# Embedding lookups, pairwise dot-product interactions and a three-layer MLP

A Trainium2 kernel in raw Bass, and a series of changes to it. Each change is traced through the code, then its result is given.

Seven tables are looked up by one-hot matmuls over a ring of three slots of `want`, `table`, `part` and `hot`; the other nineteen are gathered by indirect DMA into the two halves of `emb` and transposed in six groups per tile. The transposed features go to `xt`, from which the tensor engine computes Gram banks, spreads their columns, forms the pair rows in `zt` and runs the three layers. `steps` fixes one order of work, and the tensor, vector and scalar engines each walk that list and run their share. The bank ring `work_ps` is released by the copy counts in `s_wv` and `s_wa`, and the two `tr_ps` banks by the copy count in `s_tra`. The sync engine loads tables and weights, and each refill of a ring slot waits for the readers of that slot.

## The inputs

The reference program's inputs, by name, type and shape:

~~~text
r_dense_features: float32 [512, 128]
ids: int32 [512, 26]
tbl_0: float32 [1000, 128]
tbl_1: float32 [1250, 128]
tbl_2: float32 [125000, 128]
tbl_3: float32 [1250, 128]
tbl_4: float32 [1250, 128]
tbl_5: float32 [1000, 128]
tbl_6: float32 [12500, 128]
tbl_7: float32 [1250, 128]
tbl_8: float32 [12500, 128]
tbl_9: float32 [12500, 128]
tbl_10: float32 [12500, 128]
tbl_11: float32 [1000, 128]
tbl_12: float32 [1250, 128]
tbl_13: float32 [1250, 128]
tbl_14: float32 [1250, 128]
tbl_15: float32 [12500, 128]
tbl_16: float32 [1000, 128]
tbl_17: float32 [1000, 128]
tbl_18: float32 [1250, 128]
tbl_19: float32 [1000, 128]
tbl_20: float32 [1000, 128]
tbl_21: float32 [1000, 128]
tbl_22: float32 [1250, 128]
tbl_23: float32 [12500, 128]
tbl_24: float32 [12500, 128]
tbl_25: float32 [1000, 128]
W_top1: float32 [607, 512]
b_top1: float32 [512]
W_top2: float32 [512, 256]
b_top2: float32 [256]
W_top3: float32 [256, 1]
~~~

## The kernel

This version passes the check below.

~~~python
from contextlib import ExitStack
import concourse.bass as bass
from concourse import mybir
F32 = mybir.dt.float32
F32R = mybir.dt.float32r
I32 = mybir.dt.int32
ALU = mybir.AluOpType
ACT = mybir.ActivationFunctionType
P = 128
LOOKUP = [0, 16, 17, 19, 20, 21, 25]
ACT_CHUNKS = 1
BANK = 512
SLOTS = 32
PACK = P // SLOTS
NCH = 3
WARM = 14
def chunk_blocks(n_features):
    blocks, at = [], 0
    for c in range(0, n_features - 1, NCH):
        blocks.append((c, c + 1, at, n_features - 1 - c))
        at += n_features - 1 - c
    return blocks, at
def gather_groups(n_tables):
    groups = []
    for f in range(n_tables):
        if f in LOOKUP:
            continue
        if groups and groups[-1][-1] == f - 1 and len(groups[-1]) < BANK // P:
            groups[-1].append(f)
        else:
            groups.append([f])
    return sorted(groups, key=lambda g: -len(g))
def steps(tiles, groups, lookups, gram_banks, spread_banks):
    order = []
    for o in range(lookups):
        order.append(("lookup", 0, o))
        if o == 0:
            order.append(("inputs", 0, 0))
        if 1 <= o <= groups:
            order.append(("group", 0, o - 1))
    order += [("group", 0, g) for g in range(lookups - 1, groups)]
    for t in range(tiles):
        last = t == tiles - 1
        if t and not last:
            order += [("layer2", t - 1, m) for m in range(2)]
        order += [("gram", t, q) for q in range(gram_banks // 2)]
        if t and not last:
            order.append(("layer3", t - 1, 0))
        order += [("gram", t, q) for q in range(gram_banks // 2, gram_banks)]
        if not last:
            order.append(("dense", t, 0))
        order += [("spread", t, b) for b in range(spread_banks)]
        if not last:
            order += [("group", t + 1, 0), ("group", t + 1, 1)]
        order += [("pairs", t, h) for h in range(2)]
        if not last:
            order.append(("group", t + 1, 2))
        order += [("layer1", t, h) for h in range(2)]
        if t + 1 < tiles - 1:
            order += [("group", t + 1, g) for g in range(3, groups)]
        elif not last:
            order += [("group", t + 1, g) for g in range(3, groups - 2)]
            order += [("layer2", t, m) for m in range(2)] + [("group", t + 1, groups - 2)]
            order += [("layer3", t, 0), ("dense", t + 1, 0), ("group", t + 1, groups - 1)]
    order += [("layer2", tiles - 1, m) for m in range(2)] + [("layer3", tiles - 1, 0)]
    return order
def build(nc, dense, ids, lookup_ids, tables, W1, W1_pairs, b1, W2, b2, W3, out):
    B, D = dense.shape
    NF = len(tables)
    N = NF + 1
    TILES = B // P
    PACKS = P // PACK
    PAIRS = N * (N - 1) // 2
    BLOCKS, CH = chunk_blocks(N)
    H1, H2 = W1.shape[1], W2.shape[1]
    K1, K2 = H1 // P, H2 // P
    GROUPS = gather_groups(NF)
    NG = len(GROUPS)
    GATHERED = [f for g in GROUPS for f in g]
    COL = {f: i for i, f in enumerate(GATHERED)}
    NL = len(LOOKUP)
    ROWS = tables[LOOKUP[0]].shape[0]
    RCH = -(-ROWS // P)
    VCH = RCH - ACT_CHUNKS
    RP = ROWS // RCH
    WORK = 4
    RING = 3
    CBANK = BANK // P
    GB = PACKS // CBANK
    BANKS_OF_BLOCKS = [[0, 7], [1, 6], [2, 5, 8], [3, 4]]
    STEPS = steps(TILES, NG, NL, GB, len(BANKS_OF_BLOCKS))
    COPIED_BY = {"gram": ["VA"] * GB, "spread": ["V", "A"] * 2, "pairs": ["V", "A"], "layer2": ["V", "A"],
                 "layer3": ["A"]}
    work = [(what, t, i) for what, t, i in STEPS if what in COPIED_BY]
    NC = K1 + K2 + K2
    assert N % NCH == 0 and CH <= P and K1 == 4 and RP * RCH == ROWS and PACKS == SLOTS and K2 == 2
    with ExitStack() as ctx:
        def sb(name, shape, dt):
            return ctx.enter_context(nc.sbuf_tensor(name, shape, dt))
        def banks(name, n):
            return [ctx.enter_context(nc.psum_tensor(f"{name}{i}", [P, BANK], F32)) for i in range(n)]
        def sem(name):
            return ctx.enter_context(nc.semaphore(name))
        ident = sb("ident", [P, P], F32)
        idx = sb("idx", [P, TILES, NF], I32)
        emb = sb("emb", [P, 2, len(GATHERED), D], F32)
        dense_sb = sb("dense_sb", [P, TILES, D], F32)
        xt = sb("xt", [P, B, SLOTS], F32)
        dense_t = sb("dense_t", [P, B], F32)
        minus_row_i = sb("minus_row_i", [P, RCH], I32)
        minus_row = sb("minus_row", [P, RCH], F32)
        apart = sb("apart", [RP, B], F32)
        want = sb("want", [RP, RING, B], I32)
        table = sb("table", [RP, RING, RCH * D], F32)
        part = [sb(f"part{k}", [RP, RING, RCH * D], F32R) for k in range(2)]
        hot = sb("hot", [RP, RING, RCH, B], F32R)
        gram = sb("gram", [P, N, PACKS], F32)
        z = sb("z", [NCH * PACKS, PACK, CH], F32)
        zt = sb("zt", [CH, NCH, P], F32)
        w1a = sb("w1a", [P, H1], F32)
        w1z = sb("w1z", [CH, NCH, H1], F32)
        w1d = sb("w1d", [P, H1], F32)
        w2 = sb("w2", [P, K1, H2], F32)
        small = sb("small", [NC, P], F32)
        cols = sb("cols", [P, NC], F32)
        h1 = sb("h1", [P, K1, P], F32)
        h2 = sb("h2", [P, K2, P], F32)
        y = sb("y", [1, B], F32)
        tr_ps = banks("tr_ps", 2)
        work_ps = banks("work_ps", WORK)
        mm_ps = banks("mm_ps", 2)
        b1_col, b2_col, w3_col = cols[:, 0:K1], cols[:, K1:K1 + K2], cols[:, K1 + K2:NC]
        s_idx = sem("s_idx")
        s_dense = sem("s_dense")
        s_small = sem("s_small")
        s_w1 = sem("s_w1")
        s_w1z = sem("s_w1z")
        s_w2 = sem("s_w2")
        s_out = sem("s_out")
        s_want = [sem(f"s_want{o}") for o in range(NL)]
        s_table = [sem(f"s_table{o}") for o in range(NL)]
        s_emb = [[sem(f"s_emb{t}_{g}") for g in range(NG)] for t in range(TILES)]
        s_zero = sem("s_zero")
        s_ident = sem("s_ident")
        s_iota = sem("s_iota")
        s_pad = sem("s_pad")
        s_rowid = sem("s_rowid")
        s_part0 = sem("s_part0")
        s_part1 = sem("s_part1")
        s_hot = sem("s_hot")
        s_hot_act = sem("s_hot_act")
        s_apart = sem("s_apart")
        s_w1sum = sem("s_w1sum")
        s_zero_col = sem("s_zero_col")
        s_look = sem("s_look")
        s_lcopy = sem("s_lcopy")
        s_tr = sem("s_tr")
        s_tra = sem("s_tra")
        s_work = sem("s_work")
        s_wv = sem("s_wv")
        s_wa = sem("s_wa")
        s_l1 = sem("s_l1")
        s_h1v = sem("s_h1v")
        s_h1a = sem("s_h1a")
        FIRST = 2
        def tr_use(t, g):
            return FIRST + t * NG + g
        def use(what, t, i):
            return work.index((what, t, i))
        def work_bank(what, t, i):
            return work_ps[use(what, t, i) % WORK]
        def copies(engine, u):
            return sum(engine in COPIED_BY[what][i] for what, _, i in work[:u + 1])
        def layer1_ps(m):
            return mm_ps[m // (K1 // 2)][:, m % (K1 // 2) * P:(m % (K1 // 2) + 1) * P]
        def gram_to_sb(copy, t, q, j):
            quad = slice(j * SLOTS, (j + 1) * SLOTS)
            src = work_bank("gram", t, q)[quad, :].rearrange("p (i n) -> p i n", i=CBANK)
            return copy(gram[quad, 0:N - 1, q * CBANK:(q + 1) * CBANK].rearrange("p c i -> p i c"),
                        src[:, :, j * (N - 1):(j + 1) * (N - 1)])
        def columns_to_z(copy, t, b):
            for i, block in enumerate(BANKS_OF_BLOCKS[b]):
                _, r, at, n = BLOCKS[block]
                src = work_bank("spread", t, b)[0:NCH * PACKS, i * P:(i + 1) * P].rearrange("p (j r) -> p j r", j=PACK)
                last = copy(z[:, :, at:at + n], src[:, :, r:r + n])
            return last
        def pairs_to_zt(copy, t, h):
            n = PACK // 2
            src = work_bank("pairs", t, h)[0:CH, 0:n * NCH * PACKS]
            return copy(zt[:].rearrange("p k (q j) -> p j k q", j=PACK)[:, h * n:(h + 1) * n],
                        src.rearrange("p (j k q) -> p j k q", j=n, k=NCH))
        block = ctx.enter_context(nc.Block())
        @block.sync
        def _(sp):
            sp.dma_start(idx[:], ids.rearrange("(t p) f -> p t f", p=P)).then_inc(s_idx, 16)
            full = RP // 16 * 16
            def load_table(o):
                if o >= RING:
                    sp.wait_ge(s_part1, o - RING + 1)
                    sp.wait_ge(s_hot_act, (o - RING + 1) * ACT_CHUNKS)
                sp.dma_start(want[:, o % RING, :], lookup_ids[o].partition_broadcast(RP)).then_inc(s_want[o], 16)
                rows = tables[LOOKUP[o]].rearrange("(p c) d -> p (c d)", c=RCH)
                sp.dma_start(table[0:full, o % RING, :], rows[0:full]).then_inc(s_table[o], 16)
                sp.dma_start(table[full:RP, o % RING, :], rows[full:RP]).then_inc(s_table[o], 16)
            load_table(0)
            sp.dma_start(dense_sb[:], dense.rearrange("(t p) d -> p t d", p=P)).then_inc(s_dense, 16)
            sp.dma_start(small[0:K1, :], b1.rearrange("(k p) -> k p", p=P)).then_inc(s_small, 16)
            sp.dma_start(small[K1:K1 + K2, :], b2.rearrange("(k p) -> k p", p=P)).then_inc(s_small, 16)
            sp.dma_start(small[K1 + K2:NC, :], W3.rearrange("(k p) o -> k (p o)", p=P)).then_inc(s_small, 16)
            for o in range(1, RING + 1):
                load_table(o)
            sp.dma_start(w1a[:], W1[0:D, :]).then_inc(s_w1, 16)
            sp.dma_start(w1d[:], W1[D + PAIRS:2 * D + PAIRS, :]).then_inc(s_w1, 16)
            sp.dma_start(w1z[:], W1_pairs.rearrange("k p n -> p k n")).then_inc(s_w1z, 16)
            sp.dma_start(w2[:], W2.rearrange("(k p) n -> p k n", p=P)).then_inc(s_w2, 16)
            for o in range(RING + 1, NL):
                load_table(o)
            sp.wait_ge(s_wa, copies("A", len(work) - 1))
            sp.dma_start(out.rearrange("b o -> o b"), y[:]).then_inc(s_out, 16)
            sp.wait_ge(s_out, 16)
        @block.gpsimd
        def _(pool):
            nc.gpsimd.memset(ident[:], 0.0).then_inc(s_zero, 1)
            nc.gpsimd.iota(minus_row_i[:], pattern=[[-1, RCH]], base=0, channel_multiplier=-RCH).then_inc(s_iota, 1)
            pool.wait_ge(s_zero, 1)
            nc.gpsimd.affine_select(out=ident[:], in_=ident[:], compare_op=ALU.not_equal, fill=1.0, base=0,
                                    pattern=[[-1, P]], channel_multiplier=1).then_inc(s_ident, 1)
            pool.wait_ge(s_idx, 16)
            for t in range(TILES):
                for g, group in enumerate(GROUPS):
                    if t >= 2:
                        pool.wait_ge(s_tr, tr_use(t - 2, g) + 1)
                    for f in group:
                        nc.gpsimd.indirect_dma_start(
                            out=emb[:, t % 2, COL[f], :], out_offset=None, in_=tables[f],
                            in_offset=bass.IndirectOffsetOnAxis(ap=idx[:, t, f:f + 1], axis=0),
                        ).then_inc(s_emb[t][g], 16)
        @block.tensor
        def _(pe):
            def warm():
                pe.wait_ge(s_ident, 1)
                for _ in range(WARM):
                    nc.tensor.matmul(work_ps[0][:, 0:P], ident[:], ident[:], start=True, stop=True)
            def inputs():
                pe.wait_ge(s_dense, 16)
                for t in range(TILES):
                    last = nc.tensor.transpose(tr_ps[0][:, t * P:(t + 1) * P], dense_sb[:, t, :], ident[:])
                last.then_inc(s_tr, 1)
                pe.wait_ge(s_small, 48)
                nc.tensor.transpose(tr_ps[1][:, 0:NC], small[:], ident[0:NC, 0:NC]).then_inc(s_tr, 1)
            def lookup(o):
                if o >= 2:
                    pe.wait_ge(s_lcopy, o - 1)
                for k, made in enumerate((s_part0, s_part1)):
                    pe.wait_ge(made, o + 1)
                    for c in range(RCH):
                        if k == 0 and c < VCH:
                            pe.wait_ge(s_hot, o * VCH + c + 1)
                        elif k == 0:
                            pe.wait_ge(s_hot_act, o * ACT_CHUNKS + c - VCH + 1)
                        last = nc.tensor.matmul(mm_ps[o % 2][:, 0:B], part[k][:, o % RING, c * D:(c + 1) * D],
                                                hot[:, o % RING, c, :], start=(c == 0 and k == 0),
                                                stop=(c == RCH - 1 and k == 1))
                last.then_inc(s_look, 1)
            def group(t, g):
                u = tr_use(t, g)
                pe.wait_ge(s_emb[t][g], 16 * len(GROUPS[g]))
                pe.wait_ge(s_tra, u - 1)
                for i, f in enumerate(GROUPS[g]):
                    last = nc.tensor.transpose(tr_ps[u % 2][:, i * P:(i + 1) * P], emb[:, t % 2, COL[f], :],
                                               ident[:])
                last.then_inc(s_tr, 1)
            def bank_free(u):
                if u >= WORK:
                    pe.wait_ge(s_wv, copies("V", u - WORK))
                    pe.wait_ge(s_wa, copies("A", u - WORK))
            def gram_bank(t, q):
                if q == 0:
                    pe.wait_ge(s_tra, tr_use(t, NG - 1) + 1)
                    pe.wait_ge(s_lcopy, NL)
                    pe.wait_ge(s_pad, 1)
                bank_free(use("gram", t, q))
                for i in range(CBANK):
                    s = t * P + (q * CBANK + i) * PACK
                    dst = work_bank("gram", t, q)[:, i * P:i * P + PACK * (N - 1)]
                    last = nc.tensor.matmul(
                        dst.rearrange("p (s n) -> p s n", s=PACK),
                        xt[:, s:s + PACK, :].rearrange("p s n -> p (s n)"), xt[:, s:s + PACK, 0:N - 1],
                        start=True, stop=True)
                last.then_inc(s_work, 1)
            def spread(t, b):
                u = use("gram", t, GB - 1)
                pe.wait_ge(s_wv, copies("V", u))
                pe.wait_ge(s_wa, copies("A", u))
                pe.wait_ge(s_zero_col, 1)
                bank_free(use("spread", t, b))
                for i, block in enumerate(BANKS_OF_BLOCKS[b]):
                    c = BLOCKS[block][0]
                    last = nc.tensor.transpose(work_bank("spread", t, b)[0:NCH * PACKS, i * P:(i + 1) * P],
                                               gram[:, c:c + NCH, :].rearrange("p c q -> p (c q)"), ident[:])
                last.then_inc(s_work, 1)
            def pairs(t, h):
                u = use("spread", t, len(BANKS_OF_BLOCKS) - 1)
                pe.wait_ge(s_wv, copies("V", u))
                pe.wait_ge(s_wa, copies("A", u))
                bank_free(use("pairs", t, h))
                for i in range(PACK // 2):
                    at = i * NCH * PACKS
                    last = nc.tensor.transpose(work_bank("pairs", t, h)[0:CH, at:at + NCH * PACKS],
                                               z[:, h * PACK // 2 + i, :], ident[0:NCH * PACKS, 0:NCH * PACKS])
                last.then_inc(s_work, 1)
            def layer1_dense(t):
                if t == 0:
                    pe.wait_ge(s_w1sum, 1)
                    pe.wait_ge(s_lcopy, NL)
                else:
                    pe.wait_ge(s_h1v, 2 * t)
                    pe.wait_ge(s_h1a, 2 * t)
                for m in range(K1):
                    nc.tensor.matmul(layer1_ps(m), w1a[:, m * P:(m + 1) * P], dense_t[:, t * P:(t + 1) * P],
                                     start=(m % (K1 // 2) == 0), stop=False, skip_group_check=True)
            def layer1_pairs(t, h):
                if t == 0:
                    pe.wait_ge(s_w1z, 16)
                u = use("pairs", t, 1)
                pe.wait_ge(s_wv, copies("V", u))
                pe.wait_ge(s_wa, copies("A", u))
                for m in range(h * K1 // 2, (h + 1) * K1 // 2):
                    for k in range(NCH):
                        last = nc.tensor.matmul(layer1_ps(m), w1z[:, k, m * P:(m + 1) * P], zt[:, k, :],
                                                start=False, stop=(k == NCH - 1), skip_group_check=True)
                last.then_inc(s_l1, 1)
            def layer2(t):
                if t == 0:
                    pe.wait_ge(s_w2, 16)
                for m in range(K2):
                    bank_free(use("layer2", t, m))
                for k in range(K1):
                    pe.wait_ge(s_h1v if k < K1 // 2 else s_h1a, 2 * t + k % (K1 // 2) + 1)
                    for m in range(K2):
                        last = nc.tensor.matmul(work_bank("layer2", t, m)[:, 0:P], w2[:, k, m * P:(m + 1) * P],
                                                h1[:, k, :], start=(k == 0), stop=(k == K1 - 1))
                        if k == K1 - 1:
                            last.then_inc(s_work, 1)
            def layer3(t):
                u = use("layer2", t, K2 - 1)
                pe.wait_ge(s_wv, copies("V", u))
                pe.wait_ge(s_wa, copies("A", u))
                bank_free(use("layer3", t, 0))
                for k in range(K2):
                    last = nc.tensor.matmul(work_bank("layer3", t, 0)[0:1, 0:P], w3_col[:, k:k + 1], h2[:, k, :],
                                            start=(k == 0), stop=(k == K2 - 1))
                last.then_inc(s_work, 1)
            warm()
            for what, t, i in STEPS:
                if what == "lookup":
                    lookup(i)
                elif what == "inputs":
                    inputs()
                elif what == "group":
                    group(t, i)
                elif what == "gram":
                    gram_bank(t, i)
                elif what == "dense":
                    layer1_dense(t)
                elif what == "spread":
                    spread(t, i)
                elif what == "pairs":
                    pairs(t, i)
                elif what == "layer1":
                    layer1_pairs(t, i)
                elif what == "layer2" and i == 0:
                    layer2(t)
                elif what == "layer3":
                    layer3(t)
        @block.vector
        def _(dve):
            def rows():
                dve.wait_ge(s_iota, 1)
                nc.vector.tensor_copy(minus_row[:], minus_row_i[:]).then_inc(s_rowid, 1)
                dve.wait_ge(s_rowid, 1)
            def one_hot(o):
                dve.wait_ge(s_want[o], 16)
                for c in range(VCH):
                    nc.vector.tensor_scalar(hot[:, o % RING, c, :], want[:, o % RING, :],
                                            minus_row[0:RP, c:c + 1], 0.0, ALU.add,
                                            ALU.is_equal).then_inc(s_hot, 1)
            def build(o):
                if o >= RING:
                    dve.wait_ge(s_look, o - RING + 1)
                one_hot(o)
                dve.wait_ge(s_part0, o + 1)
                nc.vector.tensor_tensor(part[1][:, o % RING, :], table[:, o % RING, :],
                                        part[0][:, o % RING, :].bitcast(F32), ALU.subtract).then_inc(s_part1, 1)
            def gram_copy(t, q):
                dve.wait_ge(s_work, use("gram", t, q) + 1)
                for j in range(PACK // 2):
                    last = gram_to_sb(nc.vector.tensor_copy, t, q, j)
                last.then_inc(s_wv, 1)
            def spread_copy(t, b):
                dve.wait_ge(s_work, use("spread", t, b) + 1)
                columns_to_z(nc.vector.tensor_copy, t, b).then_inc(s_wv, 1)
            def pairs_copy(t):
                dve.wait_ge(s_work, use("pairs", t, 0) + 1)
                pairs_to_zt(nc.vector.tensor_copy, t, 0).then_inc(s_wv, 1)
            def w1_sum():
                dve.wait_ge(s_w1, 32)
                nc.vector.tensor_tensor(w1a[:], w1a[:], w1d[:], ALU.add).then_inc(s_w1sum, 1)
            def relu(out_, in_, bias):
                return nc.vector.tensor_scalar(out_, in_, bias, 0.0, ALU.add, ALU.max)
            def layer1_relu(t):
                if t == 0:
                    dve.wait_ge(s_tra, FIRST)
                dve.wait_ge(s_l1, 2 * t + 1)
                for m in range(K1 // 2):
                    relu(h1[:, m, :], layer1_ps(m), b1_col[:, m:m + 1]).then_inc(s_h1v, 1)
            def layer2_relu(t):
                dve.wait_ge(s_work, use("layer2", t, 0) + 1)
                relu(h2[:, 0, :], work_bank("layer2", t, 0)[:, 0:P], b2_col[:, 0:1]).then_inc(s_wv, 1)
            rows()
            nc.vector.memset(xt[:, :, N:SLOTS], 0.0).then_inc(s_pad, 1)
            build(0)
            build(1)
            nc.vector.memset(gram[:, N - 1, :], 0.0).then_inc(s_zero_col, 1)
            for what, t, i in STEPS:
                if what == "lookup" and i + 2 < NL:
                    build(i + 2)
                elif what == "lookup" and i == NL - 1:
                    w1_sum()
                elif what == "gram":
                    gram_copy(t, i)
                elif what == "spread" and i % 2 == 0:
                    spread_copy(t, i)
                elif what == "pairs" and i == 0:
                    pairs_copy(t)
                elif what == "layer1" and i == 0:
                    layer1_relu(t)
                elif what == "layer2" and i == 0:
                    layer2_relu(t)
        @block.scalar
        def _(act):
            def build(o):
                act.wait_ge(s_table[o], 32)
                if o >= RING:
                    act.wait_ge(s_look, o - RING + 1)
                nc.scalar.copy(part[0][:, o % RING, :], table[:, o % RING, :]).then_inc(s_part0, 1)
                act.wait_ge(s_want[o], 16)
                if o == 0:
                    act.wait_ge(s_rowid, 1)
                for c in range(VCH, RCH):
                    done = o * ACT_CHUNKS + c - VCH
                    if done:
                        act.wait_ge(s_hot_act, done)
                    nc.scalar.activation(apart[:], want[:, o % RING, :], ACT.Abs,
                                         bias=minus_row[0:RP, c:c + 1]).then_inc(s_apart, 1)
                    act.wait_ge(s_apart, done + 1)
                    nc.scalar.activation(hot[:, o % RING, c, :], apart[:], ACT.Relu, bias=1.0,
                                         scale=-1.0).then_inc(s_hot_act, 1)
            def lookup_copy(o):
                act.wait_ge(s_look, o + 1)
                nc.scalar.copy(xt[:, :, LOOKUP[o] + 1], mm_ps[o % 2][:, 0:B]).then_inc(s_lcopy, 1)
            def inputs_copy():
                act.wait_ge(s_tr, 1)
                nc.scalar.copy(xt[:, :, 0], tr_ps[0][:, 0:B])
                nc.scalar.copy(dense_t[:], tr_ps[0][:, 0:B]).then_inc(s_tra, 1)
                act.wait_ge(s_tr, 2)
                nc.scalar.copy(cols[:], tr_ps[1][:, 0:NC]).then_inc(s_tra, 1)
                act.wait_ge(s_tra, 2)
            def group_copy(t, g):
                u = tr_use(t, g)
                n, f = len(GROUPS[g]), GROUPS[g][0] + 1
                act.wait_ge(s_tr, u + 1)
                nc.scalar.copy(xt[:, t * P:(t + 1) * P, f:f + n].rearrange("p s f -> p f s"),
                               tr_ps[u % 2][:, 0:n * P].rearrange("p (f s) -> p f s", f=n)).then_inc(s_tra, 1)
            def gram_copy(t, q):
                act.wait_ge(s_work, use("gram", t, q) + 1)
                for j in range(PACK // 2, PACK):
                    last = gram_to_sb(nc.scalar.copy, t, q, j)
                last.then_inc(s_wa, 1)
            def spread_copy(t, b):
                act.wait_ge(s_work, use("spread", t, b) + 1)
                columns_to_z(nc.scalar.copy, t, b).then_inc(s_wa, 1)
            def pairs_copy(t):
                act.wait_ge(s_work, use("pairs", t, 1) + 1)
                pairs_to_zt(nc.scalar.copy, t, 1).then_inc(s_wa, 1)
            def relu(out_, in_, bias):
                return nc.scalar.activation(out_, in_, ACT.Relu, bias=bias)
            def layer1_relu(t):
                act.wait_ge(s_l1, 2 * t + 2)
                for m in range(K1 // 2, K1):
                    relu(h1[:, m, :], layer1_ps(m), b1_col[:, m:m + 1]).then_inc(s_h1a, 1)
            def layer2_relu(t):
                act.wait_ge(s_work, use("layer2", t, 1) + 1)
                relu(h2[:, 1, :], work_bank("layer2", t, 1)[:, 0:P], b2_col[:, 1:2]).then_inc(s_wa, 1)
            def result(t):
                act.wait_ge(s_work, use("layer3", t, 0) + 1)
                nc.scalar.copy(y[0:1, t * P:(t + 1) * P], work_bank("layer3", t, 0)[0:1, 0:P]).then_inc(s_wa, 1)
            build(0)
            build(1)
            for what, t, i in STEPS:
                if what == "lookup":
                    if i + 2 < NL:
                        build(i + 2)
                    lookup_copy(i)
                elif what == "inputs":
                    inputs_copy()
                elif what == "group":
                    group_copy(t, i)
                elif what == "gram":
                    gram_copy(t, i)
                elif what == "spread" and i % 2 == 1:
                    spread_copy(t, i)
                elif what == "pairs" and i == 1:
                    pairs_copy(t)
                elif what == "layer1" and i == 1:
                    layer1_relu(t)
                elif what == "layer2" and i == 1:
                    layer2_relu(t)
                elif what == "layer3":
                    result(t)
N_TABLES = 26
def kernel(**inputs):
    import numpy as np
    import concourse.bacc as bacc
    from concourse.bass_utils import run_bass_kernel_spmd
    nc = bacc.Bacc("TRN2", target_bir_lowering=False, num_devices=1)
    names = ["r_dense_features", "ids"] + [f"tbl_{f}" for f in range(N_TABLES)]
    names += ["W_top1", "b_top1", "W_top2", "b_top2", "W_top3"]
    arrays = {name: np.ascontiguousarray(inputs[name]) for name in names}
    arrays["lookup_ids"] = np.ascontiguousarray(arrays["ids"][:, LOOKUP].T)
    W1, D, N = arrays["W_top1"], arrays["r_dense_features"].shape[1], N_TABLES + 1
    blocks, rows = chunk_blocks(N)
    W1_pairs = np.zeros((NCH, rows, W1.shape[1]), W1.dtype)
    for q in range(NCH):
        for c0, r0, at, n in blocks:
            c = c0 + q
            first = D + c * N - c * (c + 1) // 2
            W1_pairs[q, at + c + 1 - r0:at + n] = W1[first:first + N - 1 - c]
    arrays["W1_pairs"] = W1_pairs
    aps = {name: nc.dram_tensor(f"in_{name}", a.shape, mybir.dt.from_np(a.dtype), kind="ExternalInput").ap()
           for name, a in arrays.items()}
    out = nc.dram_tensor("out", (arrays["ids"].shape[0], 1), F32, kind="ExternalOutput").ap()
    build(nc, aps["r_dense_features"], aps["ids"], aps["lookup_ids"],
          [aps[f"tbl_{f}"] for f in range(N_TABLES)],
          aps["W_top1"], aps["W1_pairs"], aps["b_top1"], aps["W_top2"], aps["b_top2"], aps["W_top3"], out)
    r = run_bass_kernel_spmd(nc, [{f"in_{name}": a for name, a in arrays.items()}], core_ids=[0])
    return r.results[0]["out"]
~~~

## The check

Each version is built for the chip and then run in the instruction-level simulator with its race detector on. The run must end, and the outputs must be finite and agree with the reference within bounds. A version can fail by a data race (a PSUM bank conflict among them), a semaphore race, a deadlock, NaN or inf, wrong values, a read of memory that it has not written, or a refusal by the build. The simulator fills memory that was never written with NaN and refuses most reads of bytes that still belong to an earlier tile.

## Change 1, to the kernel above

~~~diff
--- before.py
+++ after.py
@@ -207,13 +207,13 @@
             sp.dma_start(small[0:K1, :], b1.rearrange("(k p) -> k p", p=P)).then_inc(s_small, 16)
             sp.dma_start(small[K1:K1 + K2, :], b2.rearrange("(k p) -> k p", p=P)).then_inc(s_small, 16)
             sp.dma_start(small[K1 + K2:NC, :], W3.rearrange("(k p) o -> k (p o)", p=P)).then_inc(s_small, 16)
-            for o in range(1, RING + 1):
+            for o in range(1, RING):
                 load_table(o)
             sp.dma_start(w1a[:], W1[0:D, :]).then_inc(s_w1, 16)
             sp.dma_start(w1d[:], W1[D + PAIRS:2 * D + PAIRS, :]).then_inc(s_w1, 16)
             sp.dma_start(w1z[:], W1_pairs.rearrange("k p n -> p k n")).then_inc(s_w1z, 16)
             sp.dma_start(w2[:], W2.rearrange("(k p) n -> p k n", p=P)).then_inc(s_w2, 16)
-            for o in range(RING + 1, NL):
+            for o in range(RING, NL):
                 load_table(o)
             sp.wait_ge(s_wa, copies("A", len(work) - 1))
             sp.dma_start(out.rearrange("b o -> o b"), y[:]).then_inc(s_out, 16)
~~~

The sync engine now issues load_table(RING) with the later table loads, after the DMAs of w1a, w1d, w1z and w2 instead of before them. Two things are to be checked: whether each wait on s_part1 and s_hot_act in load_table still precedes the overwrite of its ring slot of want and table, and whether no engine needs lookup RING's table before those weight loads can be issued.

For `o >= RING`, `load_table(o)` waits `s_part1` for o - 2 and `s_hot_act` for (o - 2) * 1, and both waits sit inside the function, so they move with the call. The slot last held lookup o - 3. Its `table` is read by the scalar copy into `part[0]` and by the vector `tensor_tensor` into `part[1]`, which waits `s_part0` and raises `s_part1` to o - 2. Its `want` is read by `one_hot`, ahead of that `tensor_tensor` in a queue that the Trainium skill (PSUM — Partial Sum Buffer) calls strict FIFO, and by `ACT.Abs`. The `ACT.Relu` behind `act.wait_ge(s_apart, done + 1)` raises `s_hot_act` to o - 2. All four readers precede the refill.

The four weight DMAs carry no wait and follow `load_table(0)` to `load_table(2)`, which have none because o < 3. They are issued whatever the engines do. The load for lookup 3 then needs `s_part1` and `s_hot_act` at 1, which come from `build(0)` on the two engines, fed by table 0. No circle forms.

Verdict: it passes the check.

Result: the version passed the check.

## Change 2, on top of change 1

~~~diff
--- before.py
+++ after.py
@@ -81,7 +81,6 @@
     NL = len(LOOKUP)
     ROWS = tables[LOOKUP[0]].shape[0]
     RCH = -(-ROWS // P)
-    VCH = RCH - ACT_CHUNKS
     RP = ROWS // RCH
     WORK = 4
     RING = 3
@@ -107,9 +106,8 @@
         dense_sb = sb("dense_sb", [P, TILES, D], F32)
         xt = sb("xt", [P, B, SLOTS], F32)
         dense_t = sb("dense_t", [P, B], F32)
-        minus_row_i = sb("minus_row_i", [P, RCH], I32)
-        minus_row = sb("minus_row", [P, RCH], F32)
-        apart = sb("apart", [RP, B], F32)
+        rowid_i = sb("rowid_i", [P, RCH], I32)
+        rowid = sb("rowid", [P, RCH], F32)
         want = sb("want", [RP, RING, B], I32)
         table = sb("table", [RP, RING, RCH * D], F32)
         part = [sb(f"part{k}", [RP, RING, RCH * D], F32R) for k in range(2)]
@@ -148,8 +146,6 @@
         s_part0 = sem("s_part0")
         s_part1 = sem("s_part1")
         s_hot = sem("s_hot")
-        s_hot_act = sem("s_hot_act")
-        s_apart = sem("s_apart")
         s_w1sum = sem("s_w1sum")
         s_zero_col = sem("s_zero_col")
         s_look = sem("s_look")
@@ -197,7 +193,6 @@
             def load_table(o):
                 if o >= RING:
                     sp.wait_ge(s_part1, o - RING + 1)
-                    sp.wait_ge(s_hot_act, (o - RING + 1) * ACT_CHUNKS)
                 sp.dma_start(want[:, o % RING, :], lookup_ids[o].partition_broadcast(RP)).then_inc(s_want[o], 16)
                 rows = tables[LOOKUP[o]].rearrange("(p c) d -> p (c d)", c=RCH)
                 sp.dma_start(table[0:full, o % RING, :], rows[0:full]).then_inc(s_table[o], 16)
@@ -221,7 +216,7 @@
         @block.gpsimd
         def _(pool):
             nc.gpsimd.memset(ident[:], 0.0).then_inc(s_zero, 1)
-            nc.gpsimd.iota(minus_row_i[:], pattern=[[-1, RCH]], base=0, channel_multiplier=-RCH).then_inc(s_iota, 1)
+            nc.gpsimd.iota(rowid_i[:], pattern=[[1, RCH]], base=0, channel_multiplier=RCH).then_inc(s_iota, 1)
             pool.wait_ge(s_zero, 1)
             nc.gpsimd.affine_select(out=ident[:], in_=ident[:], compare_op=ALU.not_equal, fill=1.0, base=0,
                                     pattern=[[-1, P]], channel_multiplier=1).then_inc(s_ident, 1)
@@ -254,10 +249,8 @@
                 for k, made in enumerate((s_part0, s_part1)):
                     pe.wait_ge(made, o + 1)
                     for c in range(RCH):
-                        if k == 0 and c < VCH:
-                            pe.wait_ge(s_hot, o * VCH + c + 1)
-                        elif k == 0:
-                            pe.wait_ge(s_hot_act, o * ACT_CHUNKS + c - VCH + 1)
+                        if k == 0:
+                            pe.wait_ge(s_hot, o * RCH + c + 1)
                         last = nc.tensor.matmul(mm_ps[o % 2][:, 0:B], part[k][:, o % RING, c * D:(c + 1) * D],
                                                 hot[:, o % RING, c, :], start=(c == 0 and k == 0),
                                                 stop=(c == RCH - 1 and k == 1))
@@ -352,11 +345,10 @@
                                             start=(k == 0), stop=(k == K2 - 1))
                 last.then_inc(s_work, 1)
             warm()
+            inputs()
             for what, t, i in STEPS:
                 if what == "lookup":
                     lookup(i)
-                elif what == "inputs":
-                    inputs()
                 elif what == "group":
                     group(t, i)
                 elif what == "gram":
@@ -377,13 +369,12 @@
         def _(dve):
             def rows():
                 dve.wait_ge(s_iota, 1)
-                nc.vector.tensor_copy(minus_row[:], minus_row_i[:]).then_inc(s_rowid, 1)
+                nc.vector.tensor_copy(rowid[:], rowid_i[:]).then_inc(s_rowid, 1)
                 dve.wait_ge(s_rowid, 1)
             def one_hot(o):
                 dve.wait_ge(s_want[o], 16)
-                for c in range(VCH):
-                    nc.vector.tensor_scalar(hot[:, o % RING, c, :], want[:, o % RING, :],
-                                            minus_row[0:RP, c:c + 1], 0.0, ALU.add,
+                for c in range(RCH):
+                    nc.vector.tensor_scalar(hot[:, o % RING, c, :], want[:, o % RING, :], rowid[0:RP, c:c + 1], None,
                                             ALU.is_equal).then_inc(s_hot, 1)
             def build(o):
                 if o >= RING:
@@ -444,28 +435,9 @@
                 if o >= RING:
                     act.wait_ge(s_look, o - RING + 1)
                 nc.scalar.copy(part[0][:, o % RING, :], table[:, o % RING, :]).then_inc(s_part0, 1)
-                act.wait_ge(s_want[o], 16)
-                if o == 0:
-                    act.wait_ge(s_rowid, 1)
-                for c in range(VCH, RCH):
-                    done = o * ACT_CHUNKS + c - VCH
-                    if done:
-                        act.wait_ge(s_hot_act, done)
-                    nc.scalar.activation(apart[:], want[:, o % RING, :], ACT.Abs,
-                                         bias=minus_row[0:RP, c:c + 1]).then_inc(s_apart, 1)
-                    act.wait_ge(s_apart, done + 1)
-                    nc.scalar.activation(hot[:, o % RING, c, :], apart[:], ACT.Relu, bias=1.0,
-                                         scale=-1.0).then_inc(s_hot_act, 1)
             def lookup_copy(o):
                 act.wait_ge(s_look, o + 1)
                 nc.scalar.copy(xt[:, :, LOOKUP[o] + 1], mm_ps[o % 2][:, 0:B]).then_inc(s_lcopy, 1)
-            def inputs_copy():
-                act.wait_ge(s_tr, 1)
-                nc.scalar.copy(xt[:, :, 0], tr_ps[0][:, 0:B])
-                nc.scalar.copy(dense_t[:], tr_ps[0][:, 0:B]).then_inc(s_tra, 1)
-                act.wait_ge(s_tr, 2)
-                nc.scalar.copy(cols[:], tr_ps[1][:, 0:NC]).then_inc(s_tra, 1)
-                act.wait_ge(s_tra, 2)
             def group_copy(t, g):
                 u = tr_use(t, g)
                 n, f = len(GROUPS[g]), GROUPS[g][0] + 1
@@ -496,14 +468,18 @@
                 act.wait_ge(s_work, use("layer3", t, 0) + 1)
                 nc.scalar.copy(y[0:1, t * P:(t + 1) * P], work_bank("layer3", t, 0)[0:1, 0:P]).then_inc(s_wa, 1)
             build(0)
+            act.wait_ge(s_tr, 1)
+            nc.scalar.copy(xt[:, :, 0], tr_ps[0][:, 0:B])
+            nc.scalar.copy(dense_t[:], tr_ps[0][:, 0:B]).then_inc(s_tra, 1)
             build(1)
+            act.wait_ge(s_tr, 2)
+            nc.scalar.copy(cols[:], tr_ps[1][:, 0:NC]).then_inc(s_tra, 1)
+            act.wait_ge(s_tra, 2)
             for what, t, i in STEPS:
                 if what == "lookup":
                     if i + 2 < NL:
                         build(i + 2)
                     lookup_copy(i)
-                elif what == "inputs":
-                    inputs_copy()
                 elif what == "group":
                     group_copy(t, i)
                 elif what == "gram":
~~~

All one-hot chunks move to the vector engine with a positive rowid, and the input transposes and their copies move ahead of the step loop. Two things are to be checked: whether s_part1 alone covers every reader of want and table before load_table refills a slot, and whether the scalar engine's waits on s_tr around build(1) can always be met by inputs() on the tensor engine.

`want` now has one kind of reader, the RCH `tensor_scalar` calls of `one_hot(o)`. They stand ahead of the `tensor_tensor` into `part[1]` in the vector engine's strict FIFO queue. `table` is read by the scalar copy into `part[0]` and by that `tensor_tensor`, which waits `s_part0` for o + 1. The `tensor_tensor` raises `s_part1`, so `sp.wait_ge(s_part1, o - RING + 1)` covers all readers of lookup o - 3. The values hold too: `rowid` is p * RCH + c, the row that `"(p c) d -> p (c d)"` puts at partition p, chunk c. The tensor engine waits `s_hot` for o * RCH + c + 1, matching RCH increments per lookup.

`warm()` waits `s_ident`, which the gpsimd engine raises without the scalar engine, and `inputs()` waits `s_dense` for 16 and `s_small` for 48. The sync engine issues those loads behind `load_table(0)`, which has no wait, so `s_tr` reaches 2 without the scalar engine. `build(1)` needs only table 1. The remaining `("inputs", 0, 0)` step matches no branch, so the transposes and their copies run once, and `s_tra` stands at FIRST = 2.

Verdict: it passes the check.

Result: the version passed the check.

## Change 3, on top of change 2

~~~diff
--- before.py
+++ after.py
@@ -8,12 +8,13 @@
 ACT = mybir.ActivationFunctionType
 P = 128
 LOOKUP = [0, 16, 17, 19, 20, 21, 25]
+LAST = 5
 ACT_CHUNKS = 1
 BANK = 512
 SLOTS = 32
 PACK = P // SLOTS
 NCH = 3
-WARM = 14
+WARM = 10
 def chunk_blocks(n_features):
     blocks, at = [], 0
     for c in range(0, n_features - 1, NCH):
@@ -36,14 +37,19 @@
         order.append(("lookup", 0, o))
         if o == 0:
             order.append(("inputs", 0, 0))
-        if 1 <= o <= groups:
-            order.append(("group", 0, o - 1))
-    order += [("group", 0, g) for g in range(lookups - 1, groups)]
+        if 2 <= o < groups + 2:
+            order.append(("group", 0, o - 2))
+    order += [("group", 0, g) for g in range(lookups - 2, groups)]
     for t in range(tiles):
         last = t == tiles - 1
-        if t and not last:
+        more = [("group", t + 1, g) for g in range(groups)] if not last else []
+        if t == 0:
+            order += [more.pop(0)]
+        elif not last:
             order += [("layer2", t - 1, m) for m in range(2)]
         order += [("gram", t, q) for q in range(gram_banks // 2)]
+        if t == 0:
+            order.append(("build", tiles - 1, 0))
         if t and not last:
             order.append(("layer3", t - 1, 0))
         order += [("gram", t, q) for q in range(gram_banks // 2, gram_banks)]
~~~

The change shortens the warm-up, shifts tile 0's groups one lookup later, and adds a next-tile group and a "build" step around tile 0's first gram banks. Two things are to be checked: whether steps emits each ("group", t, g) exactly once, in the order tr_use numbers for s_tr and s_tra, and whether every engine's step loop treats ("build", tiles - 1, 0) consistently.

At t = 0 `order += [more.pop(0)]` emits `("group", 1, 0)` before the Gram banks, and the untouched `order += [("group", t + 1, 0), ("group", t + 1, 1)]` emits it again after the spreads. With NG = 6, `tr_use(1, 0)` is 8. The inputs bring `s_tr` to 2, tile 0's six groups to 8, and the first pass of `group(1, 0)` to 9.

For the tile with t - 2 = 1, the gpsimd block waits `s_tr` for 9, then gathers into the same `emb` half. The second pass waits only `s_emb[1][0]` for 64 and `s_tra` for 7; neither covers that gather. Its transposes read `emb[:, 1, COL[f], :]` with nothing ordering them against the new writes.

`("build", tiles - 1, 0)` matches no branch on any engine and is not in `COPIED_BY`, so it emits nothing. A second fault is the scalar engine's repeated `group_copy(1, 0)`, whose wait for 9 is met early. It queues behind `spread_copy(0, 3)`, while the transposes directly follow that spread, so the unordered `emb` read is met first.

Verdict: it fails with a data race.

Result: the version failed with a data race.

~~~text
RaceCondition: Single-core race (core 0)
READ(emb) without proper synchronization with prior op WRITE(emb) that updates s_emb3_0 to 16, but this READ only waited on s_emb3_0 >= 0. The prior op is SDMA packets on SWDGE queue 0 (qPoolDynamic) engines 0,1,2,3,4,5,6,7,8,9,10,11,12,13,14,15 (#57 on engine 0).
Prior Instruction I-278 :  PL DMACopy out=[dt.float32@emb_set+2432:[[4864, 128], [1, 128]]] in=[dt.float32@in_tbl_1_set:[[128, 1250], [1, 128]], dt.int32@idx_set+79:[[104, 128], [1, 1]], R[Pool_last_index_276]] queue=qPoolDynamic mode=Copy oob_is_err=True cce_op=AluOpType.bypass single_packet=False ant_dge_precooked=False  update:S[s_emb3_0]+=16
[cut]
~~~

## Change 4, on top of change 1

~~~diff
--- before.py
+++ after.py
@@ -13,7 +13,7 @@
 SLOTS = 32
 PACK = P // SLOTS
 NCH = 3
-WARM = 14
+WARM = 10
 def chunk_blocks(n_features):
     blocks, at = [], 0
     for c in range(0, n_features - 1, NCH):
@@ -36,12 +36,15 @@
         order.append(("lookup", 0, o))
         if o == 0:
             order.append(("inputs", 0, 0))
-        if 1 <= o <= groups:
-            order.append(("group", 0, o - 1))
-    order += [("group", 0, g) for g in range(lookups - 1, groups)]
+        if 2 <= o < groups + 2:
+            order.append(("group", 0, o - 2))
+    order += [("group", 0, g) for g in range(lookups - 2, groups)]
     for t in range(tiles):
         last = t == tiles - 1
-        if t and not last:
+        more = [("group", t + 1, g) for g in range(groups)] if not last else []
+        if t == 0:
+            order += [more.pop(0)]
+        elif not last:
             order += [("layer2", t - 1, m) for m in range(2)]
         order += [("gram", t, q) for q in range(gram_banks // 2)]
         if t and not last:
@@ -50,18 +53,17 @@
         if not last:
             order.append(("dense", t, 0))
         order += [("spread", t, b) for b in range(spread_banks)]
-        if not last:
-            order += [("group", t + 1, 0), ("group", t + 1, 1)]
+        order += more[:1]
         order += [("pairs", t, h) for h in range(2)]
-        if not last:
-            order.append(("group", t + 1, 2))
+        order += more[1:3]
+        more = more[3:]
         order += [("layer1", t, h) for h in range(2)]
         if t + 1 < tiles - 1:
-            order += [("group", t + 1, g) for g in range(3, groups)]
+            order += more
         elif not last:
-            order += [("group", t + 1, g) for g in range(3, groups - 2)]
-            order += [("layer2", t, m) for m in range(2)] + [("group", t + 1, groups - 2)]
-            order += [("layer3", t, 0), ("dense", t + 1, 0), ("group", t + 1, groups - 1)]
+            order += more[:-2]
+            order += [("layer2", t, m) for m in range(2)] + [more[-2]]
+            order += [("layer3", t, 0), ("dense", t + 1, 0), more[-1]]
     order += [("layer2", tiles - 1, m) for m in range(2)] + [("layer3", tiles - 1, 0)]
     return order
 def build(nc, dense, ids, lookup_ids, tables, W1, W1_pairs, b1, W2, b2, W3, out):
@@ -86,6 +88,7 @@
     WORK = 4
     RING = 3
     CBANK = BANK // P
+    GR = P - SLOTS + N - 1
     GB = PACKS // CBANK
     BANKS_OF_BLOCKS = [[0, 7], [1, 6], [2, 5, 8], [3, 4]]
     STEPS = steps(TILES, NG, NL, GB, len(BANKS_OF_BLOCKS))
@@ -144,7 +147,7 @@
         s_ident = sem("s_ident")
         s_iota = sem("s_iota")
         s_pad = sem("s_pad")
-        s_rowid = sem("s_rowid")
+        s_minus_row = sem("s_minus_row")
         s_part0 = sem("s_part0")
         s_part1 = sem("s_part1")
         s_hot = sem("s_hot")
@@ -174,7 +177,7 @@
         def layer1_ps(m):
             return mm_ps[m // (K1 // 2)][:, m % (K1 // 2) * P:(m % (K1 // 2) + 1) * P]
         def gram_to_sb(copy, t, q, j):
-            quad = slice(j * SLOTS, (j + 1) * SLOTS)
+            quad = slice(j * SLOTS, min((j + 1) * SLOTS, GR))
             src = work_bank("gram", t, q)[quad, :].rearrange("p (i n) -> p i n", i=CBANK)
             return copy(gram[quad, 0:N - 1, q * CBANK:(q + 1) * CBANK].rearrange("p c i -> p i c"),
                         src[:, :, j * (N - 1):(j + 1) * (N - 1)])
@@ -182,7 +185,7 @@
             for i, block in enumerate(BANKS_OF_BLOCKS[b]):
                 _, r, at, n = BLOCKS[block]
                 src = work_bank("spread", t, b)[0:NCH * PACKS, i * P:(i + 1) * P].rearrange("p (j r) -> p j r", j=PACK)
-                last = copy(z[:, :, at:at + n], src[:, :, r:r + n])
+                last = copy(z[:, :, at:at + n], src[:, :, r - 1:r - 1 + n])
             return last
         def pairs_to_zt(copy, t, h):
             n = PACK // 2
@@ -207,14 +210,12 @@
             sp.dma_start(small[0:K1, :], b1.rearrange("(k p) -> k p", p=P)).then_inc(s_small, 16)
             sp.dma_start(small[K1:K1 + K2, :], b2.rearrange("(k p) -> k p", p=P)).then_inc(s_small, 16)
             sp.dma_start(small[K1 + K2:NC, :], W3.rearrange("(k p) o -> k (p o)", p=P)).then_inc(s_small, 16)
-            for o in range(1, RING):
+            for o in range(1, NL):
                 load_table(o)
             sp.dma_start(w1a[:], W1[0:D, :]).then_inc(s_w1, 16)
             sp.dma_start(w1d[:], W1[D + PAIRS:2 * D + PAIRS, :]).then_inc(s_w1, 16)
             sp.dma_start(w1z[:], W1_pairs.rearrange("k p n -> p k n")).then_inc(s_w1z, 16)
             sp.dma_start(w2[:], W2.rearrange("(k p) n -> p k n", p=P)).then_inc(s_w2, 16)
-            for o in range(RING, NL):
-                load_table(o)
             sp.wait_ge(s_wa, copies("A", len(work) - 1))
             sp.dma_start(out.rearrange("b o -> o b"), y[:]).then_inc(s_out, 16)
             sp.wait_ge(s_out, 16)
@@ -352,6 +353,7 @@
                                             start=(k == 0), stop=(k == K2 - 1))
                 last.then_inc(s_work, 1)
             warm()
+            inputs()
             for what, t, i in STEPS:
                 if what == "lookup":
                     lookup(i)
@@ -377,8 +379,8 @@
         def _(dve):
             def rows():
                 dve.wait_ge(s_iota, 1)
-                nc.vector.tensor_copy(minus_row[:], minus_row_i[:]).then_inc(s_rowid, 1)
-                dve.wait_ge(s_rowid, 1)
+                nc.vector.tensor_copy(minus_row[:], minus_row_i[:]).then_inc(s_minus_row, 1)
+                dve.wait_ge(s_minus_row, 1)
             def one_hot(o):
                 dve.wait_ge(s_want[o], 16)
                 for c in range(VCH):
@@ -446,7 +448,7 @@
                 nc.scalar.copy(part[0][:, o % RING, :], table[:, o % RING, :]).then_inc(s_part0, 1)
                 act.wait_ge(s_want[o], 16)
                 if o == 0:
-                    act.wait_ge(s_rowid, 1)
+                    act.wait_ge(s_minus_row, 1)
                 for c in range(VCH, RCH):
                     done = o * ACT_CHUNKS + c - VCH
                     if done:
~~~

The change reorders group steps and table loads, calls inputs() before the step loop, and alters the gram rows copied and the columns read into z. Two things are to be checked: whether inputs() runs once, so that s_tr matches tr_use, and whether gram_bank's row layout agrees with GR and r - 1, with every gram partition that spread reads written.

The tensor engine calls `inputs()` after `warm()`, while its loop keeps `elif what == "inputs":` and `steps` still emits `("inputs", 0, 0)` after lookup 0. The input transposes therefore run twice, and the scalar engine's `inputs_copy()` once. The first pass brings `s_tr` to 2 before `lookup(0)`. The scalar engine then passes `act.wait_ge(s_look, o + 1)` for o = 0 and finds `act.wait_ge(s_tr, 1)` met by that first pass.

The second pass follows `lookup(0)` on the tensor engine and waits for no scalar copy. It writes `tr_ps[0]` while `nc.scalar.copy(xt[:, :, 0], tr_ps[0][:, 0:B])` reads the same bank on all quadrants. The Trainium skill (PSUM — Partial Sum Buffer) says such a pair is not arbitrated and raises a collision.

GR is 128 - 32 + 27 - 1 = 122, so `gram_to_sb` leaves partitions 122 to 127 of columns 0 to 25 unwritten, yet `spread` reads all 128. `gram_bank` still puts feature r at row 32j + r, which `r - 1` misses. Gram steps follow every lookup, so the unordered `tr_ps[0]` access is met first.

Verdict: it fails with a data race.

Result: the version failed with a data race.

~~~text
PsumBankConflict: PSUM bank conflict (core 0): Activation READ(tr_ps0) and the earlier PE WRITE(tr_ps0) both use PSUM bank 0, partitions 0-31, and nothing orders them: the earlier instruction is PE instruction #35 and engine Activation is only synchronized with PE instructions through #31. Two engines may not access one 2048-byte PSUM bank within the same 32-partition quadrant at the same time, reads included and whether or not their bytes overlap (here partitions 0-127 on PE and 0-127 on Activation): the bank is one single-ported RAM per partition and the hardware does not arbitrate. On trn2 the NEFF runs to completion and NRT reports TRAINIUM_NC_ERROR_TYPE_PSUM_COLLISION (NRT_EXEC_COMPLETED_WITH_ERR, code 1004), a colliding read can return corrupted data and a colliding Activation or DVE write is mostly dropped; measured for every pairing of a PE write, an Activation read or write and a DVE read or write in one block, clean across quadrants and across banks. Order the two with a semaphore wait, or put them on different banks. (neuron-cc's scheduler fences such pairs, in a pass concourse does not run; Tile serializes the accesses to each PSUM bank.)
[cut]
~~~

## Change 5, to the kernel above

~~~diff
--- before.py
+++ after.py
@@ -459,13 +459,6 @@
             def lookup_copy(o):
                 act.wait_ge(s_look, o + 1)
                 nc.scalar.copy(xt[:, :, LOOKUP[o] + 1], mm_ps[o % 2][:, 0:B]).then_inc(s_lcopy, 1)
-            def inputs_copy():
-                act.wait_ge(s_tr, 1)
-                nc.scalar.copy(xt[:, :, 0], tr_ps[0][:, 0:B])
-                nc.scalar.copy(dense_t[:], tr_ps[0][:, 0:B]).then_inc(s_tra, 1)
-                act.wait_ge(s_tr, 2)
-                nc.scalar.copy(cols[:], tr_ps[1][:, 0:NC]).then_inc(s_tra, 1)
-                act.wait_ge(s_tra, 2)
             def group_copy(t, g):
                 u = tr_use(t, g)
                 n, f = len(GROUPS[g]), GROUPS[g][0] + 1
@@ -496,14 +489,18 @@
                 act.wait_ge(s_work, use("layer3", t, 0) + 1)
                 nc.scalar.copy(y[0:1, t * P:(t + 1) * P], work_bank("layer3", t, 0)[0:1, 0:P]).then_inc(s_wa, 1)
             build(0)
+            act.wait_ge(s_tr, 1)
+            nc.scalar.copy(xt[:, :, 0], tr_ps[0][:, 0:B])
+            nc.scalar.copy(dense_t[:], tr_ps[0][:, 0:B]).then_inc(s_tra, 1)
             build(1)
+            act.wait_ge(s_tr, 2)
+            nc.scalar.copy(cols[:], tr_ps[1][:, 0:NC]).then_inc(s_tra, 1)
+            act.wait_ge(s_tra, 2)
             for what, t, i in STEPS:
                 if what == "lookup":
                     if i + 2 < NL:
                         build(i + 2)
                     lookup_copy(i)
-                elif what == "inputs":
-                    inputs_copy()
                 elif what == "group":
                     group_copy(t, i)
                 elif what == "gram":
~~~

The scalar engine's input copies leave the step loop and are placed around build(1), while the tensor engine still runs inputs() after lookup(0). Two things are to be checked: whether lookup(0) and inputs() can finish without anything the scalar engine produces after its wait on s_tr, and whether s_tra still reaches FIRST with both tr_ps banks copied before the group transposes reuse them.

`lookup(0)` waits `s_part0` for 1, `s_hot` up to VCH, `s_hot_act` for 1 and `s_part1` for 1. The scalar engine raises `s_part0` and `s_hot_act` inside `build(0)`, ahead of `act.wait_ge(s_tr, 1)`. The vector engine raises the other two in its own `build(0)`, which asks the scalar engine only for `s_part0` at 1. `inputs()` then needs `s_dense` and `s_small`, whose DMAs follow `load_table(0)` with no wait between. So `s_tr` reaches 2 while the scalar engine has given only `build(0)`. `lookup(1)` needs `build(1)`, which stands before `act.wait_ge(s_tr, 2)`.

The `xt` and `dense_t` copies both read `tr_ps[0]`, and the second raises `s_tra` to 1; the Trainium skill (PSUM — Partial Sum Buffer) calls the scalar queue strict FIFO, so the first precedes it. The `cols` copy reads `tr_ps[1]` and raises `s_tra` to 2 = FIRST. Group use 2 takes `tr_ps[0]` after waiting for 1, and use 3 takes `tr_ps[1]` after waiting for 2. The leftover "inputs" step matches no scalar branch, so each copy runs once.

Verdict: it passes the check.

Result: the version passed the check.
